# A change to a kernel

A Trainium2 kernel in raw Bass. Each change is traced through the code before it is run; then its result is given, and at the end why.

## The inputs

From the reference program:

~~~python
kernel_name = 'mk_macaron_d2_jaxref_r8_26ffb4'
~~~

The reference program's inputs, by name, type and shape:

~~~text
L0_attn_hidden_states: float32 [16, 256, 128]
L0_attn_attention_mask: int32 [4, 512]
L0_attn_Wq: float32 [128, 128]
L0_attn_bq: float32 [128]
L0_attn_Wqa: float32 [128, 128]
L0_attn_bqa: float32 [128]
L0_attn_Wk: float32 [128, 128]
L0_attn_bk: float32 [128]
L0_attn_Wka: float32 [128, 128]
L0_attn_bka: float32 [128]
L0_attn_Wv: float32 [128, 128]
L0_attn_bv: float32 [128]
L0_attn_gamma: float32 [128]
L0_attn_beta: float32 [128]
L0_ffn_gate_w: float32 [16, 128]
L0_ffn_w_gate_up: float32 [16, 128, 128]
L0_ffn_w_down: float32 [16, 64, 128]
L0_ffn_shared_w_gate: float32 [352, 128]
L0_ffn_shared_w_up: float32 [352, 128]
L0_ffn_shared_w_down: float32 [128, 352]
L0_ffn_shared_gate_w: float32 [1, 128]
L1_attn_Wq: float32 [128, 128]
L1_attn_bq: float32 [128]
L1_attn_Wk: float32 [128, 128]
L1_attn_bk: float32 [128]
L1_ffn_Wr1: float32 [64, 128]
L1_ffn_br1: float32 [64]
L1_ffn_Wr2: float32 [8, 64]
L1_ffn_br2: float32 [8]
L1_ffn_W1: float32 [8, 512, 128]
L1_ffn_b1: float32 [8, 512]
L1_ffn_W2: float32 [8, 128, 512]
L1_ffn_b2: float32 [8, 128]
~~~

## The kernel

This version passes the check below. Parts that the changes do not touch are left out, as marked.

~~~python
import math
from contextlib import ExitStack
import concourse.bass as bass
from concourse import mybir
ALU = mybir.AluOpType
ACT = mybir.ActivationFunctionType
F32 = mybir.dt.float32
F32R = mybir.dt.float32r
AX_X = mybir.AxisListType.X
P = 128
D = 128
TILES = 4
GTOK = TILES * P
SEQ = 256
GROUPS = 8
E0, F0 = 16, 64
PAIRS = E0 // 2
SHARED = 352
SH_ROWS = [128, 128, 96]
N0 = PAIRS + len(SH_ROWS)
E1, H1 = 8, 512
CH1 = H1 // P
N1 = E1 * CH1
RING = 4
LO = 32
HI_BY_ACT = (1, 3)
EPS = 1e-5
BIG = 1.0e30
INV = float(D) ** -0.5
C_G, C_H, C_D = 0, E0 * F0, 2 * E0 * F0
C_SG = C_D + PAIRS * D
C_SU, C_SD = C_SG + SHARED, C_SG + 2 * SHARED
W0_COLS = C_SD + len(SH_ROWS) * D
W1_COLS = E1 * H1
EIGHTH = W1_COLS // GROUPS
W0_PARTS = 4
W0_PART = W0_COLS // W0_PARTS
SMALL = [
# ... lines 39 to 44 left out
FIRST_SMALL = P + E0 + 1 + TILES * E0
SMALL_AT = {}
SMALL_COLS = 0
# ... lines 48 to 50 left out
def program(nc, x_in, small_in, sel_in, w0_in, w1_in, w2_in, out):
    x_dram = x_in.rearrange("a (b p) d -> p (a b) d", p=P)
    out_dram = out.rearrange("a (b p) d -> p (a b) d", p=P)
    with ExitStack() as ctx:
        def sb(name, shape, dt=F32):
            return ctx.enter_context(nc.sbuf_tensor(name, shape, dt))
        def sem(name):
            return ctx.enter_context(nc.semaphore(name))
        X = sb("x_sb", [P, GROUPS * TILES, D])
        small = sb("small_sb", [P, SMALL_COLS])
        def split_weights(name, cols):
            high = sb(name + "_high", [P, cols], F32R)
            with nc.sbuf_tensor(name + "_raw", [P, cols], F32) as raw:
                pass
            return high, sb(name + "_low", [P, cols], F32R), raw
# ... lines 66 to 69 left out
        with nc.sbuf_tensor("attn", [P, 2, RING, GTOK], F32) as attn:
# ... lines 71 to 73 left out
        with nc.sbuf_tensor("sel_raw", [64, PAIRS + 1 + E1, P], F32) as sel_raw:
# ... lines 75 to 99 left out
        bank = [ctx.enter_context(nc.psum_tensor(f"bank{i}", [P, GTOK], F32)) for i in range(8)]
        GATE, UP = bank[0:2], bank[2:4]
        RINGB = [bank[0], bank[1], bank[2], bank[7]]
        YB = [bank[3], bank[4]]
        Y0, CB, TB, RB = bank[4], bank[5], bank[6], bank[6]
        CB2 = [bank[5], bank[7]]
        def cst(name, rows=P):
            a, w = SMALL_AT[name]
            return small[0:rows, a:a + w]
        ident = cst("ident")
        B_ROWS = SMALL_AT["bqa_row"][0]
# ... lines 111 to 121 left out
        s_ct = sem("s_comb_transposed_copied")
        s_yT, s_xo = sem("s_yT"), sem("s_x_updated_by_ffn")
        s_oT = sem("s_out_transposed")
        r0 = {n: sem("s0_" + n) for n in ("chain", "logits", "d", "exp", "comb", "combT")}
# ... lines 126 to 130 left out
        ROUTE, WIDTH = (r0, r1), (E0 + 1, E1)
        A0N = ("ln", "ln_of_1", "one", "two", "ve1", "rstd1", "ve2", "rstd2", "xn", "T", "hT", "q", "k", "qt", "v", "qT", "kT", "l1",
               "d1", "vc", "e1", "wq", "pool", "mixed", "l2", "mixt", "d2", "e2", "w2", "pk")
        a0 = {n: sem("a0_" + n) for n in A0N}
        A1N = ("ln", "ln_of_1", "one", "two", "ve1", "rstd1", "xn", "xnc", "T", "xT", "q", "k", "qT", "kT", "s", "nmax", "e", "a",
               "aT", "aTc", "o")
        a1 = {n: sem("a1_" + n) for n in A1N}
        block = ctx.enter_context(nc.Block())
        def tile_of(g, j):
            return X[:, bass.ds(g * TILES + j, 1), :]
        def group_of(g):
            return X[:, bass.ts(g, TILES), :]
        def t4(ap):
            return ap.rearrange("p (j d) -> p j d", j=TILES)
        def over(col, n):
            return col.unsqueeze(2).broadcast_to([P, TILES, n])
        def down_w(w, k):
            if k < PAIRS:
                return w[:, C_D + k * D:C_D + (k + 1) * D]
            s = k - PAIRS
            return w[0:SH_ROWS[s], C_SD + s * D:C_SD + (s + 1) * D]
        def up_w(w, k, gate):
            if k < PAIRS:
                a = (C_G if gate else C_H) + k * P
                return w[:, a:a + P]
            s = k - PAIRS
            a = (C_SG if gate else C_SU) + s * P
            return w[:, a:a + SH_ROWS[s]]
        def rows(k):
            return P if k < PAIRS else SH_ROWS[k - PAIRS]
        class Chain:
            def __init__(self, eng, s, base, n=0):
                self.eng, self.s, self.base, self.n = eng, s, base, n
            def mark(self, ins):
                self.n += 1
                ins.then_inc(self.s, 1)
            def need(self):
                self.eng.wait_ge(self.s, self.base + self.n)
        def ffn_groups(eng, f, kind, occ, back, finish, then=None, to=None):
            def after(m, r, g, p):
                return (kind, m + 1, r + 1, g + 1, 1 - p)
            back(8 * f, 8 * occ, 0, 0, after(8 * f, 8 * occ, 0, 0), None)
            with eng.Fori(0, GROUPS // 2 - 1) as i:
                for p in (1, 0):
                    g = i * 2 + (2 - p)
                    back(g + 8 * f, g + 8 * occ, g, p, after(g + 8 * f, g + 8 * occ, g, p), None)
            last = (8 * f + GROUPS - 1, 8 * occ + GROUPS - 1, GROUPS - 1)
            back(*last, (GROUPS - 1) % 2, then, to)
            finish(*last)
        def attn_groups(eng, step, finish):
            step(0, 0, False, True)
            with eng.Fori(0, GROUPS // 2 - 2) as i:
                for p in (1, 0):
                    step(i * 2 + (2 - p), p, True, True)
            step(GROUPS - 3, 1, True, True)
            step(GROUPS - 2, 0, True, True)
            step(GROUPS - 1, (GROUPS - 1) % 2, True, False)
            finish(GROUPS - 1, (GROUPS - 1) % 2)
        THEN_FFN1 = (1, 2 * GROUPS, 0, 0, 0)
        def slot0(p, k):
            q = p * N0 + k
            return q % RING if q < 16 else (q - 16) % 3
        def soon0(p, k):
            return (p * N0 + k) % (2 * N0) in (0, 1, 2, 19, 20, 21)
        @block.sync
        def _(sp):
            sp.dma_start(X[:, 0:TILES, :], x_dram[:, 0:TILES, :]).then_inc(s_x0, 16)
            sp.dma_start(small[:, 0:FIRST_SMALL], small_in[:, 0:FIRST_SMALL]).then_inc(s_small, 16)
            for n in range(W0_PARTS):
                part = slice(n * W0_PART, (n + 1) * W0_PART)
                sp.dma_start(w0raw[:, part], w0_in[:, part]).then_inc(s_raw[n], 16)
                if n == 1:
                    sp.dma_start(sel_raw[:], sel_in).then_inc(s_sel_raw, 16)
            sp.dma_start(X[:, TILES:, :], x_dram[:, TILES:, :]).then_inc(s_x1, 16)
            sp.dma_start(small[:, FIRST_SMALL:], small_in[:, FIRST_SMALL:]).then_inc(s_small2, 16)
            sp.dma_start(w1raw[:], w1_in).then_inc(s_raw1, 16)
            sp.dma_start(w2raw[:], w2_in).then_inc(s_raw2, 16)
            with sp.Fori(0, GROUPS) as g:
                sp.wait_ge(s_xo, g + 3 * GROUPS + 2)
                sp.dma_start(out_dram[:, bass.ts(g, TILES), :], group_of(g)).then_inc(s_out, 16)
            sp.wait_ge(s_out, 16 * GROUPS)
        @block.gpsimd
        def _(pool):
            nc.gpsimd.memset(mhalf[:], -0.5).then_inc(s_mhalf, 1)
            nc.gpsimd.memset(euler[:], math.e).then_inc(s_mhalf, 1)
            pool.wait_ge(s_mhalf, 2)
            def power(s_in, s_done, n, p):
                pool.wait_ge(s_in, n + 1)
                nc.gpsimd.tensor_tensor(rstd[:, p, :], ve[:, p, :], mhalf[:], ALU.pow).then_inc(s_done, 1)
            def route_exp(kind, r):
                s = ROUTE[kind]
                src, dst = ((gates[:, 0], gates[:, 1]), (rt[:, 0, 0:TILES * E1], rt[:, 1, 0:TILES * E1]))[kind]
                pool.wait_ge(s["d"], r + 1)
                nc.gpsimd.tensor_tensor(dst, euler[:, 0:src.shape[1]], src, ALU.pow).then_inc(s["exp"], 1)
            def ffn0(m, r, g, p, nxt, to):
                for k in range(N0):
                    if k == 7 and nxt:
                        route_exp(nxt[0], nxt[2])
                    if k == 0 and nxt:
                        power(s_ve, s_rstd, m + 1, 1 - p)
                    if k in (6, 10) and to == 0:
                        ve_n, rstd_n = ("ve1", "rstd1") if k == 6 else ("ve2", "rstd2")
                        power(a0[ve_n], a0[rstd_n], 0, 0)
                        power(a0[ve_n], a0[rstd_n], 1, 1)
                    M, n = rows(k), slot0(p, k)
                    pool.wait_ge(s_uh, r * N0 + k + 1)
                    nc.gpsimd.tensor_tensor(lo[0:M, n, :], work[0:M, 1, n, :], hi[0:M, n, :].bitcast(F32), ALU.subtract).then_inc(s_ul, 1)
            def add_term(r, e):
                pool.wait_ge(s1_term, r * E1 + e + 1)
                if e > 1:
                    pool.wait_ge(s1_acc, r * (E1 - 1) + e - 1)
                nc.gpsimd.tensor_tensor(yT[:], yT[:], term[:, e % 2, :], ALU.add).then_inc(s1_acc, 1)
            def ffn1(m, r, g, p, nxt, to):
                if not (isinstance(g, int) and g == 0):
                    add_term(r - 1, E1 - 1)
                for e in range(1, E1 - 1):
                    if e == 3 and nxt:
                        route_exp(1, r + 1)
                    if e == 1 and nxt:
                        power(s_ve, s_rstd, m + 1, 1 - p)
                    if e == 1 and to == 1:
                        power(a1["ve1"], a1["rstd1"], 0, 0)
                        power(a1["ve1"], a1["rstd1"], 1, 1)
                    add_term(r, e)
            def finish1(m, r, g):
                add_term(r, E1 - 1)
            def front0(m, r, g, p):
                power(s_ve, s_rstd, m, p)
                route_exp(0, r)
            none = lambda *a: None
            def step0(n, p, second, norm):
                if norm and second:
                    power(a0["ve2"], a0["rstd2"], n + 1, 1 - p)
                for k, (wl, raw, wh) in enumerate(((w1l, w1raw, w1h), (w2l, w2raw, w2h))):
                    pool.wait_ge(s_w12h, n * 2 + k + 1)
                    part = bass.ts(n, EIGHTH)
                    nc.gpsimd.tensor_tensor(wl[:, part], raw[:, part], wh[:, part].bitcast(F32),
                                            ALU.subtract).then_inc(s_w12l, 1)
                if norm:
                    if isinstance(n, int) and n == GROUPS - 2:
                        power(s_ve, s_rstd, GROUPS, 0)
                    else:
                        power(a0["ve1"], a0["rstd1"], n + 2, p)
            def step1(n, p, second, norm):
                if norm and second:
                    power(a1["ve1"], a1["rstd1"], n + 1, 1 - p)
                elif not norm:
                    power(s_ve, s_rstd, 3 * GROUPS, 0)
            front0(0, 0, 0, 0)
            ffn_groups(pool, 0, 0, 0, ffn0, none, to=0)
            attn_groups(pool, step0, lambda n, p: route_exp(0, GROUPS))
            ffn_groups(pool, 1, 0, 1, ffn0, none, then=THEN_FFN1)
            ffn_groups(pool, 2, 1, 0, ffn1, finish1, to=1)
            attn_groups(pool, step1, lambda n, p: route_exp(1, GROUPS))
            ffn_groups(pool, 3, 1, 1, ffn1, finish1)
        @block.scalar
        def _(act):
            A = nc.scalar.activation
            def w0_high(n):
                part = slice(n * W0_PART, (n + 1) * W0_PART)
                act.wait_ge(s_raw[n], 16)
                A(w0h[:, part], w0raw[:, part], ACT.Copy).then_inc(s_wh, 1)
            def take_xT(m, p):
                act.wait_ge(s_T, m + 1)
                A(xT[:, p, :], TB[:], ACT.Copy)
                A(xh[:, p, :], TB[:], ACT.Copy).then_inc(s_xh, 1)
            def take_comb(s, r, m, p):
                act.wait_ge(s["combT"], r + 1)
                A(combT[:, p, :], RB[0:64, :], ACT.Copy).then_inc(s_ct, 1)
            def hidden(r):
                act.wait_ge(r1["hid"], r + 1)
                A(hr[0:64, :], RB[0:64, :], ACT.Gelu, bias=cst("br1", 64)).then_inc(r1["gelu"], 1)
            def front0(m, r, g, p):
                w0_high(0)
                w0_high(1)
                take_xT(m, p)
                act.wait_ge(s_sel_raw, 16)
                A(sel[:], sel_raw[:], ACT.Copy).then_inc(s_sel, 1)
                w0_high(2)
                w0_high(3)
                take_comb(r0, r, m, p)
            def ahead0(n, p):
                act.wait_ge(a0["T"], n + 1)
                A(xT[:, p, :], bank[6 + p][:], ACT.Identity, bias=cst("beta"), scale=cst("gamma")).then_inc(a0["hT"], 1)
            def ahead1(n, p):
                act.wait_ge(a1["T"], n + 1)
                A(xT[:, p, :], bank[6 + p][:], ACT.Copy).then_inc(a1["xT"], 1)
            def take_y(r):
                act.wait_ge(s_dn, r * N0)
                A(yT[:], Y0[:], ACT.Copy).then_inc(s_yT, 1)
            def back0(m, r, g, p, nxt, to):
                def high(k):
                    M, n = rows(k), slot0(p, k)
                    act.wait_ge(s_u, r * N0 + k + 1)
                    if soon0(p, k) and not (isinstance(g, int) and g == 0 and k < 3):
                        act.wait_ge(s_dn, r * N0 + k - 2)
                    A(hi[0:M, n, :], work[0:M, 1, n, :], ACT.Copy).then_inc(s_uh, 1)
                kind, mn, rn, gn, pn = nxt or (None,) * 5
                for k in range(N0):
                    M = rows(k)
# ... lines 331 to 336 left out
                    if nxt and k == 4:
                        take_xT(mn, pn)
                    if kind == 1 and k == 6:
                        hidden(rn)
                    if nxt and k == 10:
                        take_comb(ROUTE[kind], rn, mn, pn)
                high(N0 - 1)
                if to == 0:
                    ahead0(0, 0)
            def finish0(m, r, g):
                take_y(r + 1)
            def back1(m, r, g, p, nxt, to):
                for kk in range(N1):
                    e, c = divmod(kk, CH1)
                    act.wait_ge(s1_up, r * N1 + kk + 1)
                    b = small[:, SMALL_AT["b1"][0] + kk:SMALL_AT["b1"][0] + kk + 1]
                    A(work[:, 0, kk % RING, :], RINGB[kk % RING][:], ACT.Gelu, bias=b).then_inc(s1_he, 1)
                    if c in HI_BY_ACT:
                        A(hi[:, kk % RING, :], RINGB[kk % RING][:], ACT.Gelu, bias=b).then_inc(s1_hiA, 1)
                    if c == 2:
                        act.wait_ge(s1_cbp, r * E1 + e + 1)
                        A(comb_bc[:, e % 2, :], CB[:], ACT.Copy).then_inc(s1_cb, 1)
                    if nxt and kk == 11:
                        take_xT(m + 1, 1 - p)
                    if to == 1 and kk == 11:
                        ahead1(0, 0)
                    if nxt and kk == 16:
                        hidden(r + 1)
                    if nxt and kk == 30:
                        take_comb(r1, r + 1, m + 1, 1 - p)
            none = lambda *a: None
            def attn0():
                def softmax_exp(n, d, e, p):
                    act.wait_ge(a0[d], n + 1)
                    for j in range(TILES):
                        cols = slice(j * D, (j + 1) * D)
                        ins = A(work[:, p, 1, cols], bank[p][:, cols], ACT.Exp, bias=mx[:, p, j:j + 1], scale=INV,
                                accum_out=rsum[:, p, j:j + 1])
                    ins.then_inc(a0[e], 1)
# ... lines 376 to 394 left out
                def finish(n, p):
                    softmax_exp(n, "d2", "e2", p)
                    take_comb(r0, GROUPS, GROUPS, 0)
# ... lines 398 to 400 left out
            def attn1():
                def transposed(n, p):
                    act.wait_ge(a1["aT"], n + 1)
                    A(attn[:, 1, 2 * p, :], bank[2 + p][:], ACT.Copy)
                    A(attn[:, 1, 2 * p + 1, :], bank[6 + p][:], ACT.Copy).then_inc(a1["aTc"], 1)
                def step(n, p, second, norm):
# ... lines 407 to 410 left out
                    if second:
                        transposed(n - 1, 1 - p)
                    else:
                        ahead1(n + 1, 1 - p)
                    act.wait_ge(a1["xn"], n + 1)
# ... lines 416 to 428 left out
                def finish(n, p):
                    transposed(n, p)
                    hidden(GROUPS)
                    take_comb(r1, GROUPS, 3 * GROUPS, 0)
# ... lines 433 to 436 left out
            act.wait_ge(s_hr1, 1)
            ffn_groups(act, 0, 0, 0, back0, finish0, to=0)
            attn0()
            ffn_groups(act, 1, 0, 1, back0, finish0, then=THEN_FFN1)
            ffn_groups(act, 2, 1, 0, back1, none, to=1)
            attn1()
            ffn_groups(act, 3, 1, 1, back1, none)
        @block.tensor
        def _(pe):
            MM = nc.tensor.matmul
            def three(dst, w_hi, w_lo, x_hi, x_lo, start, stop):
                MM(dst, w_hi, x_hi, start=start, stop=False)
                MM(dst, w_hi, x_lo, start=False, stop=False)
                return MM(dst, w_lo, x_hi, start=False, stop=stop)
            def transpose4(dst, src, n=P):
                for j in range(TILES):
                    last = nc.tensor.transpose(dst[0:n, j * P:(j + 1) * P], src(j), ident)
                return last
            def is_first(g):
                return isinstance(g, int) and g == 0
            def front_T(m, p):
                pe.wait_ge(s_xn, m + 1)
                transpose4(TB, lambda j: xn[:, p, j, :]).then_inc(s_T, 1)
            def logits0(m, r, p):
                pe.wait_ge(s_xl, m + 1)
                for j in range(TILES):
                    last = MM(RB[:, j * 32:j * 32 + E0 + 1], xT[:, p, j * P:(j + 1) * P], cst("gate0"),
                              start=True, stop=True)
                last.then_inc(r0["logits"], 1)
            def comb_T(s, r):
                pe.wait_ge(s["comb"], r + 1)
                transpose4(RB, lambda j: cm[:, j, :].bitcast(F32)).then_inc(s["combT"], 1)
            def out_T(s, count):
                pe.wait_ge(s, count)
                transpose4(TB, lambda j: yT[:, j * P:(j + 1) * P]).then_inc(s_oT, 1)
            def ahead(s, n, p):
                pe.wait_ge(s["xn"], n + 1)
                transpose4(bank[6 + p], lambda j: xn[:, p, j, :]).then_inc(s["T"], 1)
            def hidden(m, r, p):
                pe.wait_ge(s_xl, m + 1)
                MM(RB[0:64, :], cst("wr1"), xT[:, p, :], start=True, stop=True).then_inc(r1["hid"], 1)
            def logits1(r):
                pe.wait_ge(r1["gelu"], r + 1)
                for j in range(TILES):
                    last = MM(RB[:, j * 32:j * 32 + E1], hr[0:65, j * P:(j + 1) * P], cst("wr2", 65),
                              start=True, stop=True)
                last.then_inc(r1["logits"], 1)
            def up0(m, r, p, k):
                if k >= N0:
                    return up0(m + 1, r + 1, 1 - p, k - N0)
                M = rows(k)
# ... lines 488 to 497 left out
            def spread0(m, r, p, k):
                if k >= N0:
                    return spread0(m + 1, r + 1, 1 - p, k - N0)
                if k > PAIRS:
                    return
                if k == 0:
                    pe.wait_ge(s_ct, m + 1)
                if k >= 2:
                    pe.wait_ge(s_u, r * N0 + k - 1)
                elif not is_first(r):
                    pe.wait_ge(s_u, (r - 1) * N0 + PAIRS if k == 0 else r * N0)
                MM(CB2[(p + k) % 2][:], sel[:, k, :], combT[:, p, :], start=True, stop=True).then_inc(s_cb, 1)
            def down0(r, p, k):
                M, n = rows(k), slot0(p, k)
                if k == 0 and not is_first(r):
                    pe.wait_ge(s_yT, r)
                pe.wait_ge(s_ul, r * N0 + k + 1)
                three(Y0[:], down_w(w0h, k), down_w(w0l, k), hi[0:M, n, :], lo[0:M, n, :],
                      k == 0, k == N0 - 1).then_inc(s_dn, 1)
            def front0(m, r, g, p):
                front_T(m, p)
                logits0(m, r, p)
                pe.wait_ge(s_wl, 2)
                up0(m, r, p, 0)
                up0(m, r, p, 1)
                comb_T(r0, r)
                pe.wait_ge(s_sel, 1)
                spread0(m, r, p, 0)
                pe.wait_ge(s_wl, W0_PARTS)
            def back0(m, r, g, p, nxt, to):
                kind, mn, rn, gn, pn = nxt or (None,) * 5
                last = N0 if kind == 0 else 0
                for k in range(N0):
                    if k + 1 < N0:
# ... lines 532 to 542 left out
                    if nxt and k == 2:
                        pe.wait_ge(s_xo, m + 1)
                        front_T(mn, pn)
                    if nxt and k == 4:
                        logits0(mn, rn, pn) if kind == 0 else hidden(mn, rn, pn)
                    if kind == 1 and k == 5:
                        logits1(rn)
                    if nxt and k == 9:
                        comb_T(ROUTE[kind], rn)
                if to == 0:
                    pe.wait_ge(s_xo, m + 1)
                    ahead(a0, 0, 0)
            def start_a0(n, p):
                pe.wait_ge(a0["hT"], n + 1)
                MM(bank[p][:], cst("wq"), xT[:, p, :], start=True, stop=True).then_inc(a0["q"], 1)
            def keys(n, p):
                MM(bank[2 + p][:], cst("wk"), xT[:, p, :], start=True, stop=True).then_inc(a0["k"], 1)
            def start_a1(n, p):
                pe.wait_ge(a1["xT"], n + 1)
                MM(bank[2 + p][:], cst("wk1"), xT[:, p, :], start=True, stop=True).then_inc(a1["k"], 1)
                if not (isinstance(n, int) and n < 2):
                    pe.wait_ge(a1["two"], n - 1)
                MM(bank[p][:], cst("wq1"), xT[:, p, :], start=True, stop=True).then_inc(a1["q"], 1)
            def finish0(m, r, g):
                down0(r, g % 2, N0 - 1)
                if m == GROUPS - 1:
                    pe.wait_ge(s_small2, 16)
                    pe.wait_ge(s_blo, 1)
                    start_a0(0, 0)
                    keys(0, 0)
                    pe.wait_ge(a0["hT"], 1)
                out_T(s_yT, r + 1)
            def up1(m, r, p, kk):
                if kk >= N1:
                    return up1(m + 1, r + 1, 1 - p, kk - N1)
                if kk == 0:
                    pe.wait_ge(s_xl, m + 1)
                ws = slice(kk * P, (kk + 1) * P)
                three(RINGB[kk % RING][:], w1h[:, ws], w1l[:, ws], xh[:, p, :], xl[:, p, :], True, True).then_inc(s1_up, 1)
            def start1(m, r, p):
                for kk in range(RING - 1):
                    up1(m, r, p, kk)
            def back1(m, r, g, p, nxt, to):
                def down(kk):
                    e, c = divmod(kk, CH1)
                    first = is_first(r)
                    if c == 0:
                        if e >= 1 or not first:
                            pe.wait_ge(s1_cb, r * E1 + e)
                        if e >= 2 or not first:
                            pe.wait_ge(s1_term, r * E1 + e - 1)
                        MM(CB[:], sel[:, PAIRS + 1 + e, :], combT[:, p, :], start=True, stop=True).then_inc(s1_cbp, 1)
                    ws = slice(kk * P, (kk + 1) * P)
                    pe.wait_ge(s1_lo, r * N1 + kk + 1)
                    last = three(YB[e % 2][:], w2h[:, ws], w2l[:, ws], hi[:, kk % RING, :], lo[:, kk % RING, :],
                                 c == 0, c == CH1 - 1)
                    if c == CH1 - 1:
                        last.then_inc(s1_Y, 1)
                if is_first(r):
                    start1(m, r, p)
                for kk in range(N1):
                    if kk + RING - 1 < N1 or nxt:
                        up1(m, r, p, kk + RING - 1)
                    if kk == 0:
                        pe.wait_ge(s_ct, m + 1)
                    down(kk)
                    if kk == 2 and not is_first(g):
                        out_T(s1_acc, r * (E1 - 1))
                    if nxt and kk == 8:
                        pe.wait_ge(s_xo, m + 1)
                        front_T(m + 1, 1 - p)
                    if to == 1 and kk == 8:
                        pe.wait_ge(s_xo, m + 1)
                        ahead(a1, 0, 0)
                    if nxt and kk == 12:
                        hidden(m + 1, r + 1, 1 - p)
                    if nxt and kk == 15:
                        logits1(r + 1)
                    if nxt and kk == 26:
                        comb_T(r1, r + 1)
            def finish1(m, r, g):
                if m == 3 * GROUPS - 1:
                    start_a1(0, 0)
                    pe.wait_ge(a1["xT"], 1)
                out_T(s1_acc, (r + 1) * (E1 - 1))
            def tok_major(dst, src, w, bias=None):
                if bias is not None:
                    row = brow[:, bias, :].unsqueeze(1).broadcast_to([64, TILES, D])
                    MM(dst[:], sel[:, PAIRS + 1, :], row, start=True, stop=False)
                for j in range(TILES):
                    last = MM(dst[:, j * D:(j + 1) * D], src[:, j * P:(j + 1) * P], w, start=(bias is None),
                              stop=(bias is None or j == TILES - 1))
                return last
            def attn0():
                tri0, tri1 = cst("tri0"), cst("tri1")
                def w(p, j):
                    return work[:, p, 2, j * D:(j + 1) * D]
                def pool(n, p):
                    pe.wait_ge(a0["wq"], n + 1)
                    pe.wait_ge(a0["kT"], n + 1)
                    for b in (0, 1):
                        MM(bank[2 + p][:, b * SEQ:(b + 1) * SEQ], w(p, 2 * b), tri0, start=True, stop=False)
                        last = MM(bank[2 + p][:, b * SEQ + P:(b + 1) * SEQ], w(p, 2 * b + 1), tri1, start=False, stop=True)
                    last.then_inc(a0["pool"], 1)
                def mixed_keys(n, p):
                    pe.wait_ge(a0["mixed"], n + 1)
                    mixed = attn[:, 1, p, :]
                    tok_major(bank[p], mixed, cst("wka"), 1).then_inc(a0["l2"], 1)
                    transpose4(bank[4 + p], lambda j: mixed[:, j * P:(j + 1) * P]).then_inc(a0["mixt"], 1)
                def pool_keys(n, p):
                    pe.wait_ge(a0["w2"], n + 1)
                    dst = lambda j: bank[2 + p][:, j * D:(j + 1) * D]
                    for b in (0, 1):
                        MM(dst(2 * b), tri0[:, 0:P], w(p, 2 * b), start=True, stop=True)
                        MM(dst(2 * b + 1), tri0[:, P:SEQ], w(p, 2 * b), start=True, stop=False)
                        last = MM(dst(2 * b + 1), tri1, w(p, 2 * b + 1), start=False, stop=True)
                    last.then_inc(a0["pk"], 1)
                def step(n, p, second, norm):
                    if not is_first(n):
                        start_a0(n, p)
                    if second:
# ... lines 664 to 666 left out
                        keys(n, p)
                    else:
                        ahead(a0, n + 1, 1 - p)
                    pe.wait_ge(a0["qT"], n + 1)
# ... lines 671 to 674 left out
                    if is_first(n):
                        pe.wait_ge(s_xo, GROUPS + 1)
                    tok_major(bank[6 + p], xT[:, p, :], cst("wv"), 2).then_inc(a0["v"], 1)
                    if second:
                        if norm:
                            ahead(a0, n + 1, 1 - p)
                        else:
                            pe.wait_ge(a0["vc"], n)
                            front_T(GROUPS, 0)
                        pool_keys(n - 1, 1 - p)
                def finish(n, p):
                    pool(n, p)
                    logits0(GROUPS, GROUPS, 0)
                    mixed_keys(n, p)
                    pe.wait_ge(a0["two"], 4 * n)
                    up0(GROUPS, GROUPS, 0, 0)
                    pool_keys(n, p)
                    comb_T(r0, GROUPS)
                    pe.wait_ge(a0["two"], 4 * GROUPS)
                    up0(GROUPS, GROUPS, 0, 1)
                    spread0(GROUPS, GROUPS, 0, 0)
                attn_groups(pe, step, finish)
            def attn1():
                def weights_T(n, p):
                    pe.wait_ge(a1["a"], n + 1)
                    for j in range(TILES):
                        for h in (0, 1):
                            at = (j % 2) * SEQ + h * P
                            last = nc.tensor.transpose(bank[2 + 4 * h + p][:, j * P:(j + 1) * P],
                                                       work[:, p, 2 + j // 2, at:at + P], ident)
                    last.then_inc(a1["aT"], 1)
                def apply(n, p):
                    pe.wait_ge(a1["aTc"], n + 1)
                    pe.wait_ge(a1["xnc"], n + 1)
                    v = lambda j: comb_bc[:, p, j * D:(j + 1) * D]
                    for j in range(TILES):
                        b = j // 2
                        dst = bank[p][:, j * D:(j + 1) * D]
                        MM(dst, ident, v(j), start=True, stop=False)
                        for h in (0, 1):
                            last = MM(dst, attn[:, 1, 2 * p + h, j * P:(j + 1) * P], v(2 * b + h),
                                      start=False, stop=(h == 1))
                    last.then_inc(a1["o"], 1)
                def step(n, p, second, norm):
                    if not is_first(n):
                        start_a1(n, p)
                    if second:
                        weights_T(n - 1, 1 - p)
                    else:
                        ahead(a1, n + 1, 1 - p)
                    pe.wait_ge(a1["qT"], n + 1)
# ... lines 726 to 731 left out
                    if second:
                        apply(n - 1, 1 - p)
                        if norm:
                            ahead(a1, n + 1, 1 - p)
                        else:
                            front_T(3 * GROUPS, 0)
                def finish(n, p):
                    weights_T(n, p)
                    hidden(3 * GROUPS, GROUPS, 0)
                    pe.wait_ge(a1["two"], n)
                    up1(3 * GROUPS, GROUPS, 0, 0)
                    apply(n, p)
                    logits1(GROUPS)
                    pe.wait_ge(a1["two"], GROUPS)
                    up1(3 * GROUPS, GROUPS, 0, 1)
                    up1(3 * GROUPS, GROUPS, 0, 2)
                    comb_T(r1, GROUPS)
# ... lines 749 to 751 left out
            pe.wait_ge(s_hr1, 1)
            ffn_groups(pe, 0, 0, 0, back0, finish0, to=0)
            attn0()
            ffn_groups(pe, 1, 0, 1, back0, finish0, then=THEN_FFN1)
            pe.wait_ge(s_w12l, 2 * GROUPS)
            ffn_groups(pe, 2, 1, 0, back1, finish1, to=1)
            attn1()
            ffn_groups(pe, 3, 1, 1, back1, finish1)
        @block.vector
        def _(dve):
            V = nc.vector
            V.memset(hr[64:65, :], 1.0).then_inc(s_hr1, 1)
            V.memset(cm[:].bitcast(F32), 0.0).then_inc(s_xo, 1)
            def w0_low(n):
                part = slice(n * W0_PART, (n + 1) * W0_PART)
                dve.wait_ge(s_wh, n + 1)
                V.tensor_tensor(w0l[:, part], w0raw[:, part], w0h[:, part].bitcast(F32), ALU.subtract).then_inc(s_wl, 1)
            dve.wait_ge(s_small, 16)
            dve.wait_ge(s_x0, 16)
            dve.wait_ge(s_xo, 1)
            def variance(ch, src, p):
                for j in range(TILES):
                    last = V.bn_stats(st[:, p, j, :], src(j))
                ch.mark(last)
                yield
                ch.need()
                V.memset(hold[:, p:p + 1], 0.0)
                for j in range(TILES):
                    last = V.bn_aggr(mv[:, p, j, :], st[:, p, j, :])
                ch.mark(last)
                yield
                ch.need()
            def plus_eps(p):
                return V.tensor_scalar(ve[:, p, :], mv[:, p, :, 1], EPS, None, ALU.add)
            def normed(src, p):
                for j in range(TILES):
                    last = V.tensor_scalar(xn[:, p, j:j + 1, :], src(j), mv[:, p, j, 0:1], rstd[:, p, j:j + 1],
                                           ALU.subtract, ALU.mult)
                return last
            def stats(ch, m, g, p):
                yield from variance(ch, lambda j: tile_of(g, j), p)
                plus_eps(p).then_inc(s_ve, 1)
            def norm_of(m, g, p):
                dve.wait_ge(s_rstd, m + 1)
                normed(lambda j: tile_of(g, j), p).then_inc(s_xn, 1)
            def split(m, p):
                dve.wait_ge(s_xh, m + 1)
                V.tensor_tensor(xl[:, p, :], TB[:], xh[:, p, :].bitcast(F32), ALU.subtract).then_inc(s_xl, 1)
            def tab(i, w):
                return rt[:, i, 0:TILES * w].rearrange("p (j e) -> p j e", j=TILES)
            def route_max(ch, s, r, E, w):
# ... lines 803 to 810 left out
                if w > E:
                    ch.mark(ins)
                    yield
                    ch.need()
                else:
                    ins.then_inc(s["d"], 1)
                    yield
                    dve.wait_ge(s["d"], r + 1)
            def route_top2(ch, s, r, E, w):
# ... lines 820 to 833 left out
                if w > E:
                    V.tensor_reduce(gates[:, 0, 0:TILES], tab(4, E), AX_X, ALU.max).then_inc(s["d"], 1)
                    yield
                    dve.wait_ge(s["d"], r + 1)
                else:
                    ch.mark(V.tensor_reduce(gates[:, 0, 0:TILES], tab(4, E), AX_X, ALU.max))
                    yield
# ... lines 841 to 853 left out
            def comb_parts(ch, s, src, w):
                ch.mark(V.tensor_scalar(cm[:, :, 0:w], src, 0.5, None, ALU.mult))
                yield
                ch.need()
                V.scalar_tensor_tensor(cm[:, :, LO:LO + w], src, 0.5, cm[:, :, 0:w].bitcast(F32), ALU.mult,
                                       ALU.subtract).then_inc(s["comb"], 1)
# ... lines 860 to 897 left out
                ch.need()
                ch.mark(V.tensor_tensor(tab(7, E1), tab(4, E1), over(rmx[:, 6, :], E1), ALU.mult))
                yield
                ch.need()
                yield from comb_parts(ch, r1, tab(7, E1), E1)
                assert ch.n == K1C, ch.n
            def all_of(steps):
                for _ in steps:
                    pass
            def add_out(g, n):
                dve.wait_ge(s_oT, n)
                V.tensor_tensor(group_of(g), group_of(g), t4(TB[:]), ALU.add).then_inc(s_xo, 1)
            def front0(m, r, g, p):
                ch = Chain(dve, r0["chain"], r * K0C)
                all_of(stats(ch, m, g, p))
                w0_low(0)
                norm_of(m, g, p)
                w0_low(1)
                split(m, p)
                routing = route0(ch, r)
                some(routing, 8)
                w0_low(2)
                all_of(routing)
                w0_low(3)
                dve.wait_ge(s_x1, 16)
            def norm_chain(s, n, count, done=0):
                if isinstance(n, int) and n == 1:
                    return Chain(dve, s["ln_of_1"], 0, done)
                return Chain(dve, s["ln"], 0 if isinstance(n, int) and n == 0 else (n - 1) * count, done)
            def layer_norms(n, p):
                yield from norms_head(n, p)
                yield
                yield from norms_rest(n, p)
            def norms_head(n, p):
                yield from variance(norm_chain(a0, n, 5), lambda j: tile_of(n, j), p)
                plus_eps(p).then_inc(a0["ve1"], 1)
            def norms_rest(n, p):
                ch = norm_chain(a0, n, 5, 2)
                dve.wait_ge(a0["rstd1"], n + 1)
                ch.mark(normed(lambda j: tile_of(n, j), p))
                yield
                ch.need()
                yield from variance(ch, lambda j: xn[:, p, j, :], p)
                plus_eps(p).then_inc(a0["ve2"], 1)
                yield
                dve.wait_ge(a0["rstd2"], n + 1)
                normed(lambda j: xn[:, p, j:j + 1, :], p).then_inc(a0["xn"], 1)
            def layer_norm(n, p):
                ch = norm_chain(a1, n, 2)
                yield from variance(ch, lambda j: tile_of(n, j), p)
                plus_eps(p).then_inc(a1["ve1"], 1)
                yield
                dve.wait_ge(a1["rstd1"], n + 1)
                normed(lambda j: tile_of(n, j), p).then_inc(a1["xn"], 1)
            def some(steps, n):
                for _ in range(n):
                    next(steps, None)
            def back0(m, r, g, p, nxt, to):
                kind, mn, rn, gn, pn = nxt or (None,) * 5
                if nxt:
                    ch = Chain(dve, ROUTE[kind]["chain"], rn * (K0C, K1C)[kind])
                    ahead = stats(ch, mn, gn, pn)
                    routing = (route0, route1)[kind](ch, rn)
                for k in range(N0):
                    M, n = rows(k), slot0(p, k)
                    S, U = work[0:M, 0, n, :], work[0:M, 1, n, :]
                    dve.wait_ge(s_silu, r * N0 + k + 1)
                    dve.wait_ge(s_up, r * N0 + k + 1)
                    V.tensor_tensor(S, S, UP[(p + k) % 2][0:M, :], ALU.mult).then_inc(s_t, 1)
                    if nxt:
                        if k <= 1:
                            some(ahead, 1)
                        if k >= 6 + kind:
                            some(routing, 2)
                    dve.wait_ge(s_cb, r * (PAIRS + 1) + min(k, PAIRS) + 1)
                    dve.wait_ge(s_t, r * N0 + k + 1)
                    if soon0(p, k) and not (isinstance(g, int) and g == 0 and k < 3):
                        dve.wait_ge(s_ul, r * N0 + k - 2)
                    V.tensor_tensor(U, S, CB2[(p + min(k, PAIRS)) % 2][0:M, :], ALU.mult).then_inc(s_u, 1)
                    if nxt and k == 0:
                        all_of(ahead)
                    if nxt and k == 1:
                        norm_of(mn, gn, pn)
                    if k == 2 and (not isinstance(g, int) or g > 0):
                        add_out(g - 1, m)
                    if nxt and k == 4:
                        split(mn, pn)
                    if nxt and k >= 5 + kind:
                        some(routing, 2 if kind == 0 else 3)
                    if nxt and k == 9:
                        all_of(routing)
                    if to == 0 and k == 2:
                        norms = in_turns(layer_norms(0, 0), layer_norms(1, 1))
                        dve.wait_ge(s_xo, m + 1)
                    if to == 0 and k >= 3:
                        some(norms, 2)
            def finish(m, r, g):
                add_out(g, m + 1)
            def back1(m, r, g, p, nxt, to):
                NA = len(HI_BY_ACT)
                ND = CH1 - NA
                seen_a = seen_d = 0
                if nxt:
                    ch = Chain(dve, r1["chain"], (r + 1) * K1C)
                    ahead = stats(ch, m + 1, g + 1, 1 - p)
                    routing = route1(ch, r + 1)
                for kk in range(N1):
                    e, c = divmod(kk, CH1)
                    he, h, l = work[:, 0, kk % RING, :], hi[:, kk % RING, :], lo[:, kk % RING, :]
                    dve.wait_ge(s1_he, r * N1 + kk + 1)
                    if c in HI_BY_ACT:
                        seen_a += 1
                        dve.wait_ge(s1_hiA, r * (E1 * NA) + seen_a)
                    else:
                        seen_d += 1
                        V.tensor_scalar(h, he, 1.0, None, ALU.mult).then_inc(s1_hiD, 1)
                        if nxt and 3 <= kk <= 7:
                            next(ahead, None)
                        if nxt and kk >= 17:
                            next(routing, None)
                        dve.wait_ge(s1_hiD, r * (E1 * ND) + seen_d)
                    V.tensor_tensor(l, he, h.bitcast(F32), ALU.subtract).then_inc(s1_lo, 1)
                    if c == 3 and e:
                        weigh(r, e - 1)
                    if kk == 1 and (not isinstance(g, int) or g > 0):
                        weigh(r - 1, E1 - 1)
                    if kk == 5 and (not isinstance(g, int) or g > 0):
                        add_out(g - 1, m)
                    if to == 1 and kk == 5:
                        norms = in_turns(layer_norm(0, 0), layer_norm(1, 1))
                        dve.wait_ge(s_xo, m + 1)
                    if to == 1 and 6 <= kk <= 8:
                        some(norms, 2)
                    if to == 1 and kk == 9:
                        all_of(norms)
                    if nxt and kk == 7:
                        all_of(ahead)
                    if nxt and kk == 9:
                        norm_of(m + 1, g + 1, 1 - p)
                    if nxt and kk == 13:
                        split(m + 1, 1 - p)
                    if nxt and 17 <= kk < 27:
                        next(routing, None)
                    if nxt and kk == 27:
                        all_of(routing)
            def finish1(m, r, g):
                weigh(r, E1 - 1)
                finish(m, r, g)
            def weigh(r, e):
                dve.wait_ge(s1_Y, r * E1 + e + 1)
                dve.wait_ge(s1_cb, r * E1 + e + 1)
                if e >= 3:
                    dve.wait_ge(s1_acc, r * (E1 - 1) + e - 2)
                dst = term[:, e % 2, :] if e else yT[:]
                b = SMALL_AT["b2"][0] + e
                V.scalar_tensor_tensor(dst, YB[e % 2][:], small[:, b:b + 1], comb_bc[:, e % 2, :], ALU.add,
                                       ALU.mult).then_inc(s1_term, 1)
            def first_norm(m, r, p):
                first = 0 if m == GROUPS else 1
                ch = Chain(dve, ROUTE[first]["chain"], r * (K0C, K1C)[first])
                yield from stats(ch, m, 0, p)
                yield
                norm_of(m, 0, p)
            def in_turns(*all_steps):
                left = list(all_steps)
                while left:
                    for steps in list(left):
                        if next(steps, all_steps) is all_steps:
                            left.remove(steps)
                        else:
                            yield
            def attn0():
                s = a0
                def maximum(ch, n, p, lsem, dsem):
                    dve.wait_ge(s[lsem], n + 1)
                    ch.mark(V.tensor_reduce(mx[:, 2 + p, :], t4(bank[p][:]), AX_X, ALU.max))
                    yield
                    ch.need()
                    V.tensor_scalar(mx[:, p, :], mx[:, 2 + p, :], -INV, None, ALU.mult).then_inc(s[dsem], 1)
                def weights(ch, n, p, esem, bysem, wsem):
                    dve.wait_ge(s[esem], n + 1)
                    ch.mark(V.reciprocal(rinv[:, p, :], rsum[:, p, :]))
                    yield
                    ch.need()
                    dve.wait_ge(s[bysem], n + 1)
                    for j in range(TILES):
                        cols = slice(j * D, (j + 1) * D)
                        last = V.scalar_tensor_tensor(work[:, p, 2, cols], work[:, p, 1, cols], rinv[:, p, j:j + 1],
                                                      bank[4 + p][:, cols], ALU.mult, ALU.mult)
                    last.then_inc(s[wsem], 1)
                def mix(n, p):
                    dve.wait_ge(s["pool"], n + 1)
                    V.tensor_tensor(attn[:, 1, p, :], bank[2 + p][:], attn[:, 0, 2 + p, :], ALU.mult)\
                        .then_inc(s["mixed"], 1)
                def update(ch, n, p):
                    dve.wait_ge(s["vc"], n + 1)
                    dve.wait_ge(s["pk"], n + 1)
                    ch.mark(V.tensor_tensor(term[:, p, :], bank[2 + p][:], comb_bc[:, p, :], ALU.mult))
                    yield
                    ch.need()
                    ch.mark(V.tensor_tensor(group_of(n), group_of(n), t4(term[:, p, :]), ALU.add))
                def step(n, p, second, norm):
                    one, two = Chain(dve, s["one"], n * 2), Chain(dve, s["two"], (n - 1) * 4)
                    norms = norms_rest(n + 1, 1 - p) if second and norm else iter(())
                    some(norms, 1)
                    if second:
                        mix(n - 1, 1 - p)
                    some(norms, 3)
                    if second:
                        all_of(maximum(two, n - 1, 1 - p, "l2", "d2"))
                    all_of(maximum(one, n, p, "l1", "d1"))
                    all_of(norms)
                    if not norm:
                        norm_of(GROUPS, 0, 0)
                    if second:
                        all_of(weights(two, n - 1, 1 - p, "e2", "mixt", "w2"))
                    all_of(weights(one, n, p, "e1", "qt", "wq"))
                    if norm:
                        first = isinstance(n, int) and n == GROUPS - 2
                        all_of(stats(Chain(dve, r0["chain"], GROUPS * K0C), GROUPS, 0, 0) if first else norms_head(n + 2, p))
                    else:
                        split(GROUPS, 0)
                    if second:
                        all_of(update(two, n - 1, 1 - p))
                        two.need()
                def finish(n, p):
                    two = Chain(dve, s["two"], n * 4)
                    routing = route0(Chain(dve, r0["chain"], GROUPS * K0C, 2), GROUPS)
                    mix(n, p)
                    some(routing, 4)
                    all_of(maximum(two, n, p, "l2", "d2"))
                    some(routing, 5)
                    all_of(weights(two, n, p, "e2", "mixt", "w2"))
                    all_of(routing)
                    all_of(update(two, n, p))
                    two.need()
                attn_groups(dve, step, finish)
            def attn1():
                s = a1
                def maximum(ch, n, p):
                    dve.wait_ge(s["s"], n + 1)
                    for b in (0, 1):
                        last = V.tensor_reduce(mx[:, 2 + p, 2 * b:2 * b + 2],
                                               bank[4 * b + p][:].rearrange("q (j t) -> q j t", j=2), AX_X, ALU.max)
                    ch.mark(last)
                    yield
                    ch.need()
                    V.tensor_scalar(mx[:, p, :], mx[:, 2 + p, :], -INV, None, ALU.mult).then_inc(s["nmax"], 1)
# ... lines 1146 to 1161 left out
                def update(n, p):
                    dve.wait_ge(s["o"], n + 1)
                    V.tensor_tensor(group_of(n), group_of(n), t4(bank[p][:]), ALU.add).then_inc(s["two"], 1)
                def step(n, p, second, norm):
                    one = Chain(dve, s["one"], n * 4)
                    norms = first_norm(3 * GROUPS, GROUPS, 0)
                    if norm:
                        norms = layer_norm(n + 1, 1 - p) if second else iter(())
                    some(norms, 3)
                    all_of(maximum(one, n, p))
                    all_of(norms)
                    if second:
                        update(n - 1, 1 - p)
# ... lines 1175 to 1177 left out
                def finish(n, p):
                    routing = route1(Chain(dve, r1["chain"], GROUPS * K1C, 2), GROUPS)
                    update(n, p)
                    all_of(routing)
                    dve.wait_ge(s["two"], n + 1)
# ... lines 1183 to 1187 left out
            V.tensor_tensor(low, small[LO:64, B_ROWS:B_ROWS + 3 * D], low.bitcast(F32), ALU.subtract).then_inc(s_blo, 1)
            ffn_groups(dve, 0, 0, 0, back0, finish, to=0)
            dve.wait_ge(s_xo, 1 + GROUPS)
            attn0()
            ffn_groups(dve, 1, 0, 1, back0, finish, then=THEN_FFN1)
            dve.wait_ge(s_xo, 1 + 2 * GROUPS)
            ffn_groups(dve, 2, 1, 0, back1, finish1, to=1)
            dve.wait_ge(s_xo, 1 + 3 * GROUPS)
            attn1()
            ffn_groups(dve, 3, 1, 1, back1, finish1)
K0C, K1C = 18, 17
def kernel(**inputs):
# ... lines 1200 to 1204 left out
    def col(v):
        out = np.zeros((P, 1), np.float32)
        out[:v.shape[0], 0] = v
        return out
    def block_of(v, width):
        out = np.zeros((P, width), np.float32)
        out[:v.shape[0], :v.shape[1]] = v
        return out
    tok = np.arange(SEQ)
    mean_to = (tok[:, None] <= tok[None, :]) / (tok[None, :] + 1.0)
    tie = np.tile(np.arange(E0, 0, -1, dtype=np.float32), TILES)
# ... lines 1216 to 1256 left out
    args = [nc.dram_tensor(n, v.shape, mb.dt.from_np(v.dtype), kind="ExternalInput").ap() for n, v in arrays.items()]
    args.append(nc.dram_tensor("out", arrays["x"].shape, F32, kind="ExternalOutput").ap())
# ... lines 1259 to 1262 left out
~~~

## The check

Each version is built for the chip and then run in the instruction-level simulator with its race detector on. The run must end, and the outputs must be finite and agree with the reference within bounds. A version can fail by a data race, a semaphore race, a deadlock, NaN or inf, wrong values, a read of memory that it has not written, or a refusal by the build. The simulator fills memory that was never written with NaN and refuses most reads of bytes that still belong to an earlier tile.

## Change 1, to the kernel above

~~~diff
--- before.py
+++ after.py
@@ -226,10 +226,10 @@
                 for k in range(N0):
                     if k == 7 and nxt:
                         route_exp(nxt[0], nxt[2])
-                    if k == 0 and nxt:
+                    if k == 1 and nxt:
                         power(s_ve, s_rstd, m + 1, 1 - p)
-                    if k in (6, 10) and to == 0:
-                        ve_n, rstd_n = ("ve1", "rstd1") if k == 6 else ("ve2", "rstd2")
+                    if k in (5, 10) and to == 0:
+                        ve_n, rstd_n = ("ve1", "rstd1") if k == 5 else ("ve2", "rstd2")
                         power(a0[ve_n], a0[rstd_n], 0, 0)
                         power(a0[ve_n], a0[rstd_n], 1, 1)
                     M, n = rows(k), slot0(p, k)
@@ -965,10 +965,14 @@
                     dve.wait_ge(s_up, r * N0 + k + 1)
                     V.tensor_tensor(S, S, UP[(p + k) % 2][0:M, :], ALU.mult).then_inc(s_t, 1)
                     if nxt:
-                        if k <= 1:
+                        if k == 0:
                             some(ahead, 1)
+                        if k == 2:
+                            norm_of(mn, gn, pn)
                         if k >= 6 + kind:
                             some(routing, 2)
+                    if to == 0 and 6 <= k < N0 - 1:
+                        some(norms, 1)
                     dve.wait_ge(s_cb, r * (PAIRS + 1) + min(k, PAIRS) + 1)
                     dve.wait_ge(s_t, r * N0 + k + 1)
                     if soon0(p, k) and not (isinstance(g, int) and g == 0 and k < 3):
@@ -976,8 +980,6 @@
                     V.tensor_tensor(U, S, CB2[(p + min(k, PAIRS)) % 2][0:M, :], ALU.mult).then_inc(s_u, 1)
                     if nxt and k == 0:
                         all_of(ahead)
-                    if nxt and k == 1:
-                        norm_of(mn, gn, pn)
                     if k == 2 and (not isinstance(g, int) or g > 0):
                         add_out(g - 1, m)
                     if nxt and k == 4:
@@ -986,11 +988,11 @@
                         some(routing, 2 if kind == 0 else 3)
                     if nxt and k == 9:
                         all_of(routing)
-                    if to == 0 and k == 2:
+                    if to == 0 and k == 0:
                         norms = in_turns(layer_norms(0, 0), layer_norms(1, 1))
-                        dve.wait_ge(s_xo, m + 1)
-                    if to == 0 and k >= 3:
-                        some(norms, 2)
+                        dve.wait_ge(s_xo, m)
+                    if to == 0:
+                        some(norms, 1 if k < N0 - 1 else 2)
             def finish(m, r, g):
                 add_out(g, m + 1)
             def back1(m, r, g, p, nxt, to):
~~~

### Trace

1. Hunks in order.
 - Pool `ffn0`: the `s_ve`/`s_rstd` power moves from k=0 to k=1. The first `to == 0` pair (`ve1`, `rstd1`) moves from k=6 to k=5.
 - DVE `back0`, before U: `some(ahead, 1)` runs at k=0 only. `norm_of(mn, gn, pn)` moves to k=2, between the S and U multiplies. A new `some(norms, 1)` runs for 6 <= k < 10 (N0 = 8 + 3 = 11).
 - DVE `back0`, after U: the old `norm_of` at k=1 is gone.
 - DVE tail: `norms` is created at k=0 instead of k=2, `s_xo` is awaited at m instead of m+1, and the steps become 1 per k, with 2 at k=10.
 - Buffers: st, mv, hold, ve, rstd, xn, and reads of X. No shape or bank changes.

2. Pool power at k=1. `power` waits `s_ve` >= m+2. DVE issues `plus_eps(p).then_inc(s_ve, 1)` inside `all_of(ahead)`, after U(0). Before the change `some(ahead, 1)` at k=1 found an exhausted generator, so its removal alters nothing. Pool now does lo(0) first, which needs `s_uh` >= r*N0+1, then the power, then lo(1). All marks of the chain are still taken: one before U(0), the second inside `all_of`.

3. Can `norm_of` before U(2) close a cycle? It waits `s_rstd` >= m+2, so Pool must have passed lo(0). lo(0) needs ACT's high(0), which needs `s_u` for k=0, and U(0) is already issued. For p=0, `soon0` adds `s_dn` >= r*N0 - 2, a down product of the previous group, k=8. That product needs the previous group's lo(8), and that lo needs the previous group's U(8). Nothing printed on this path needs U(2). Part of ACT's loop and of PE's `back0` is left out, but high(N0-1) after the ACT loop and down0(N0-1) in `finish0` show lags of one step. The printed waits close the question.

4. PE at k=2: `pe.wait_ge(s_xo, m + 1)` then `front_T`, which waits `s_xn`. DVE issues `norm_of`, then U(2), then `add_out(g - 1, m)`. PE's `s_xo` wait already needed `add_out` after U(2), so moving `norm_of` just ahead of U(2) gives PE no later gate. U(2) waits `s_cb` for spread 2; `spread0` at k=2 waits `s_u` for U(0) only, not the new transpose. No loop forms.

5. Does the moved normalisation overwrite xn in use? Slot 1-p was last read by the transpose of two norms ago. `split` waited on `s_xh`, which ACT raises after `s_T`, so that transpose had ended. The `mv[:, 1 - p]` and `rstd` values it reads are for the next group, and nothing in the moved span rewrites them: for `nxt` the ahead generator is exhausted, and no `to == 0` norms exist there. The S operand is untouched, and `s_t` is still awaited before U(2).

6. The `to == 0` call is the last group of the first FFN: m = 7, r = 7, g = 7, p = 1, `nxt` None. The wait is now `s_xo` >= 7. Increments: 1 from the memset of cm, and `add_out(0)` through `add_out(5)` in groups 1 to 6, giving 7. Does value 7 cover the data read? The norms read `tile_of(0, j)` and `tile_of(1, j)`; their adds raised the count to 2 and 3. All increments come from DVE, which the Trainium skill describes as strict FIFO. `add_out(6, 7)` at k=2 writes group 6 only, which these norms never touch. The later reader of group 6 stands behind `dve.wait_ge(s_xo, 1 + GROUPS)`.

7. Number the `next` calls. One `layer_norms` has seven yields: stats, aggregate, `ve1` out, normed, stats, aggregate, `ve2` out; then the final normed ends it. In turns over A (0) and B (1), call 5 emits A's `ve1`, call 6 B's, call 7 waits `rstd1` >= 1, call 8 waits `rstd1` >= 2, calls 13 and 14 emit `ve2`, and call 15 runs both endings.
 New schedule: k=0..5 give calls 1..6; k=6 gives 7 before U and 8 after; k=7 gives 9, 10; k=8 gives 11, 12; k=9 gives 13, 14; k=10 gives 15 plus an empty one. The generators are exhausted before `back` returns, so `a0["xn"]` reaches 2 as before. `norms` exists from k=0, before its first use ahead of U at k=6.

8. Pool at k=5 waits `ve1` >= 1 and >= 2 before lo(5). Could DVE need lo(5) before call 6? Calls 5 and 6 follow U(4) and U(5). U(5), with p=1, has index 16, not in `soon0`, so it has no `s_ul` wait. up0(5) is two ahead of its consumer per `front0`'s two initial calls, and its own predecessors in the down products are below 5. lo(5) itself needs U(5) through `s_uh`, so Pool's new wait adds only a few DVE instructions after U(5). Closed by `pool.wait_ge(s_uh, r * N0 + k + 1)`.

9. DVE at k=6 now waits `rstd1` >= 1 before U(6). Pool must finish lo(4), whose high(4) needs U(4); then it has `ve1` at 2 from DVE k=5. Neither needs U(6). U(8) has index 19 and waits `s_ul` >= r*N0+6, that is lo(5), which follows the powers; those are served by then.

10. Pool at k=10 waits `ve2` 1 and 2. Calls 13 and 14 sit around U(9). U(9) needs lo(6) and U(10) needs lo(7), both before Pool's k=10. Call 15 waits `rstd2` 1 and 2, served before lo(10). No circular wait.

11. Reuse of the small buffers by the earlier start. Call 1 writes `st[:, 0]` and call 2 `st[:, 1]`. The last aggregate read of `st[:, 1]` was in group 6, k=0, and was awaited with `ch.need()`. Call 4 writes `mv[:, 1]`; its last reader was norm_of(7) in group 6, whose completion reached DVE through `s_xn`, `s_T`, `s_xh` and split(7). `ve[:, 1]` was read by Pool before `s_rstd` = 8, awaited there. xn slots 0 and 1 were transposed before split(6) and split(7). Pool's `rstd` writes at k=5 follow `ve1`, which follows those readers. At the second pass, `ve` is rewritten in call 13 after `rstd1` was awaited, and `rstd` at Pool k=10 after the first normed was marked and awaited.

12. Does any same-engine read lose its wait? Within each chain, stats to aggregate to `plus_eps` is still separated by `ch.need()`. A uses `ln`, B uses `ln_of_1`, and the counts run 1 to 5 on each, so no increments of one can satisfy the other.

13. Weighing: the riskiest new access is the read of X groups 0 and 1 at k=0 and k=1 behind `s_xo` >= 7, closed by the count in step 6. The riskiest wait is `rstd1` ahead of U(6), closed in step 9 by Pool needing only U(4) and the two `ve1` values. The residual doubt lies in the omitted PE and ACT lines. The forecast is that the version runs to its end with the same values.

Verdict before the run: it passes the check (chance of passing: 90 in 100).

### Result

The version passed the check.

## Why change 1 passed

A near version deadlocked:

~~~text
DeadlockException: Deadlock detected!
simulate(): machine quiescent with 39 timeline(s) still parked — deadlock:
  core 0 I-1179: parked on SemWait { wait: SyncWait { sync_type: semaphore, id: 140, ant_name: Some("s0_scaled"), wait_mode: sem_ge_imm, wait_value: Some(79), wait_reg: None }, receive_overhead_ns: 8 }
  core 0 I-12651: parked on SemWait { wait: SyncWait { sync_type: semaphore, id: 129, ant_name: Some("s_x_updated_by_ffn"), wait_mode: sem_ge_reg, wait_value: None, wait_reg: Some("SP_tmp_68") }, receive_overhead_ns: 0 }
[cut]
~~~

From that version to this one:

~~~diff
--- before.py
+++ after.py
@@ -991,5 +991,5 @@
                     if to == 0 and k == 0:
                         norms = in_turns(layer_norms(0, 0), layer_norms(1, 1))
-                        dve.wait_ge(s_xo, m + 1)
+                        dve.wait_ge(s_xo, m)
                     if to == 0:
                         some(norms, 1 if k < N0 - 1 else 2)
~~~

The place most easily broken is the wait for `s_xo` at `if to == 0 and k == 0:`. That call has m = 7. By then `s_xo` has received 1 from the memset of `cm` and 6 from `add_out(0)` to `add_out(5)`, each issued at k=2 of groups 1 to 6: 7 in all. The eighth increment is `add_out(6)`, which DVE itself issues at k=2 of this same call. `dve.wait_ge(s_xo, m)` asks for 7, which earlier instructions supply. Those include the adds into X groups 0 and 1 that the norms read.

The near version asked for `m + 1`, 8, at k=0, so DVE stood in front of its own increment. The message fits. One instruction is parked on `s0_scaled` at 79 = 7*11 + 2. That is likely `s_u` for U(1) of this group, because U(0), the 78th, precedes the wait and U(1) follows it. The semaphore's declaration is left out. Another is parked on `s_x_updated_by_ffn` with a register value, likely the output loop of `sp`. DVE's own parked line is not among the two printed.

The rule comes from the code: a queue cannot wait for an increment it issues later. The other moves keep their order through `s_rstd`, `ve1`, `ve2` and `s_uh`.

On a chip. No chip run of this version is shown, and a pass in the simulator leaves that open.

The trace in hindsight. The forecast was right. Step 6 decided it: it counted 1 + 6 = 7 increments and placed `add_out(6, 7)` at k=2, after the wait. It did not say that 8 would have deadlocked, which the near run shows. The recount in step 7 also holds: seven yields each, call 15 ending both generators, calls 7 and 8 at k=6. The indices 16 and 19 and the `s_ul` values hold as well. Step 4 is false for group 0 of an FFN that uses `back0`: `add_out` runs only for g > 0, so there PE's `s_xo` wait needs nothing from k=2, and the `s_xn` gate does move later, from behind U(1) to behind the S multiply of k=2. The pass shows that this closes no cycle. Step 8 rests partly on left-out lines of PE's `back0` ("up0(5) is two ahead"), as do the lag arguments of step 3. The pass settles, for the simulator, that those lines close no cycle.

To carry over. When a block with a semaphore wait moves earlier in an engine's program, recount the increments issued before the new place, and check that the awaited value does not include one that the same engine issues later.
